# A change to a kernel

A Trainium2 kernel in raw Bass. Each change is traced through the code before it is run; then its result is given, and at the end why.

## The inputs

The reference program's inputs, by name, type and shape:

~~~text
L0_attn_x: float32 [1, 2048, 128]
L0_attn_in_proj_w: float32 [772, 128]
L0_attn_conv_w: float32 [512, 4]
L0_attn_conv_b: float32 [512]
L0_attn_dt_bias: float32 [4]
L0_attn_A_log: float32 [4]
L0_attn_D: float32 [4]
L0_attn_norm_w: float32 [256]
L0_attn_out_proj_w: float32 [128, 256]
L0_attn_ln_w: float32 [128]
L0_attn_ln_b: float32 [128]
L0_ffn_wqkv: float32 [2, 128, 1536]
L0_ffn_q_scale: float32 [2, 64]
L0_ffn_k_scale: float32 [2, 64]
L0_ffn_wo: float32 [2, 512, 128]
L0_ffn_ln_g: float32 [2, 128]
L0_ffn_ln_b: float32 [2, 128]
L0_ffn_w1: float32 [2, 128, 682]
L0_ffn_b1: float32 [2, 682]
L0_ffn_w2: float32 [2, 341, 128]
L0_ffn_b2: float32 [2, 128]
L1_attn_w_down_q: float32 [64, 128]
L1_attn_w_down_kv: float32 [64, 128]
L1_attn_w_up_q: float32 [1024, 64]
L1_attn_w_up_k: float32 [1024, 64]
L1_attn_w_up_v: float32 [1024, 64]
L1_attn_w_out: float32 [128, 1024]
L1_attn_ln_scale: float32 [128]
L1_attn_ln_bias: float32 [128]
L1_ffn_input_ids: int32 [2, 64]
L1_ffn_gate_w: float32 [16, 128]
L1_ffn_gate_b: float32 [16]
L1_ffn_w13: float32 [16, 128, 128]
L1_ffn_w2: float32 [16, 128, 64]
L1_ffn_w13_s: float32 [128, 128]
L1_ffn_w2_s: float32 [128, 64]
~~~

## The kernel

This version passes the check below. Parts that the changes do not touch are left out, as marked.

~~~python
import concourse.bass as bass
from concourse import mybir
from concourse.alu_op_type import AluOpType as ALU
from contextlib import ExitStack
import numpy as np
F32 = mybir.dt.float32
F32R = mybir.dt.float32r
BF16 = mybir.dt.bfloat16
ACT = mybir.ActivationFunctionType
AX = mybir.AxisListType
P = 128
D = 128
S = 2048
T = S // P
CH = 512
NC = S // CH
# ... lines 17 to 33 left out
    def sb(self, name, shape, dt=F32):
        return self.stack.enter_context(self.nc.sbuf_tensor(f"{self.name}.{name}", shape, dt))
# ... lines 36 to 45 left out
        def _(pool):
            for _, sem in Space.used:
                pool.sem_clear(sem)
# ... lines 49 to 56 left out
        order, var_ready, std_ready = sp.sem("order"), sp.sem("var"), sp.sem("std")
# ... lines 58 to 88 left out
                def _(pool):
                    nc.gpsimd.tensor_tensor(residual[:], residual[:], shift.unsqueeze(1).broadcast_to([P, T, D]),
                                            ALU.add).then_inc(shifted, 1)
            @block.scalar
            def _(act):
                act.wait_ge(eps_ready, 1)
                act.wait_ge(var_ready, 1)
                nc.scalar.activation(spread[:], moments[:, :, 1], ACT.Sqrt,
                                     bias=eps[:, 0:1]).then_inc(std_ready, 1)
HEADS_S, HEAD_S, STATE = 4, 64, 128
# ... lines 99 to 101 left out
    ident, upto, after, ones = const["ident"], const["upto"], const["after"], const["ones"]
# ... lines 103 to 108 left out
        rows = sp.sb("rows", [P, 3 * HEADS_S + 2 * D])
# ... lines 110 to 124 left out
            turn_done, xT_ready, pads = sa.sem("turn_done"), sa.sem("xT_ready"), sa.sem("pads")
# ... lines 126 to 129 left out
                def _(sync):
                    for dst, src in ((w_xbc, "w_xbc"), (w_zdt, "w_zdt"), (conv_w, "conv_w"), (conv_b, "conv_b"),
                                     (rows, "ss_rows"), (norm_w, "norm_w"), (w_out, "w_out_s")):
                        sync.dma_start(dst[:], dram[src]).then_inc(w_loaded, 16)
                @block.gpsimd
                def _(pool):
                    nc.gpsimd.memset(raw[:, :, 0:TAPS - 1], 0.0).then_inc(pads, 1)
# ... lines 137 to 188 left out
                def _(dve):
                    link = Chain(dve, order)
                    dve.wait_ge(pads, 1)
                    dve.wait_ge(w_loaded, 7 * 16)
                    for ct in range(4):
                        dve.wait_ge(raw_ready, NC * (ct + 1))
                        link(nc.vector.tensor_scalar(xbc[:, ct], raw[:, ct % 2, 0:S], conv_w[:, ct, 0:1], None,
                                                     ALU.mult))
                        for k in range(1, TAPS):
                            ins = nc.vector.scalar_tensor_tensor(out=xbc[:, ct], in0=raw[:, ct % 2, k:k + S],
                                                                 scalar=conv_w[:, ct, k:k + 1], in1=xbc[:, ct],
                                                                 op0=ALU.mult, op1=ALU.add)
                            if k < TAPS - 1:
                                link(ins)
                        ins.then_inc(conv_done, 1)
# ... lines 204 to 243 left out
                def _(act):
                    nc.scalar.activation(a_exp[:], a_log, ACT.Exp).then_inc(d_a, 1)
                    act.wait_ge(d_v, 1)
                    nc.scalar.activation(e[:], size[:], ACT.Exp, scale=-1.0).then_inc(d_a, 1)
                    act.wait_ge(d_v, 2)
                    nc.scalar.activation(lu[:], u[:], ACT.Ln).then_inc(d_a, 1)
                    act.wait_ge(sums_done, 1)
                    nc.scalar.activation(grow[:], sums[:, 0:3 * HT].rearrange("p (k n) -> p k n", k=3), ACT.Exp)\
                        .then_inc(grown, 1)
                @block.tensor
                def _(pe):
                    pe.wait_ge(d_v, 3)
                    flat = decay[:].rearrange("p t h -> p (t h)")
                    for k, mask in enumerate((upto, after, ones)):
                        ins = nc.tensor.matmul(sums[:, k * HT:(k + 1) * HT], mask[:], flat, start=True, stop=True)
                    ins.then_inc(sums_done, 1)
        grow_upto = grow[:, 0].rearrange("p (t h) -> p t h", h=HEADS_S)
        grow_all = grow[:, 2].rearrange("p (t h) -> p t h", h=HEADS_S)
        def per_head(ap, width=HEAD_S):
# ... lines 263 to 339 left out
                def _(act):
                    for c in range(T):
                        act.wait_ge(m["front"], c + 1)
                        if c >= 2:
                            act.wait_ge(m["st_done"], c - 1)
                            act.wait_ge(m["x_ready"], c - 1)
                        nc.scalar.activation(xb[:, c % 2], turned[:, c % 2, 0:3 * P], ACT.Copy)\
                            .then_inc(m["xb_ready"], 1)
                        if c >= 2:
                            act.wait_ge(m["mix_ready"], c - 1)
                        nc.scalar.activation(fade[:, c % 2], between[:, c % 2], ACT.Exp).then_inc(m["fade_ready"], 1)
# ... lines 351 to 389 left out
            total = sd.sb("total", [P, T])
# ... lines 391 to 395 left out
            m = {n: sd.sem(n) for n in ("turn_done", "yT_ready", "prod_done", "out_ready", "total_ready", "rms_ready",
                                        "order", "eps_ready", "sq")}
# ... lines 398 to 436 left out
                def _(dve):
                    nc.vector.memset(eps[:], EPS).then_inc(m["eps_ready"], 1)
                    dve.wait_ge(m["total_ready"], 1)
                    nc.vector.reciprocal(rms[:], rms[:]).then_inc(m["rms_ready"], 1)
                    dve.wait_ge(m["rms_ready"], 1)
                    for t in range(T):
                        dve.wait_ge(m["prod_done"], t + 1)
                        nc.vector.scalar_tensor_tensor(out=out_tok[:, t], in0=prod[:, t % 2, 0:D],
                                                       scalar=rms[:, t:t + 1], in1=x_tok[:, t], op0=ALU.mult,
                                                       op1=ALU.add).then_inc(m["out_ready"], 1)
# ... lines 447 to 450 left out
HEADS_L, HEAD_L, WINDOW = 8, 64, 64
# ... lines 452 to 467 left out
def project_qkv(nc, dram, const, tables, layer, src, wo, qkT, v, inverse):
    ident, plain_turns = const["ident"], tables["turns"]
    LAG = 3
    SLOTS = LAG + 1
    QK = 2 * INNER_L
    with Space(nc, f"lp{layer}") as s:
        wqkv = s.sb("wqkv", [P, 3 * INNER_L])
        rows = s.sb("rows", [P, 4 * HEAD_L])
# ... lines 476 to 479 left out
        crossed = s.sb("crossed", [P, 2, QK])
# ... lines 481 to 483 left out
        m = {n: s.sem(n) for n in ("turn_done", "low_ready", "high_ready", "zeroed", "qk_done", "v_done", "v_read",
                                   "square_ready", "summed", "clipped", "root_ready", "inverse_ready", "cos_done",
                                   "sin_done", "added", "scaled", "pairs_done", "q_taken", "k_taken", "turns_ready",
                                   "w_loaded", "rows_loaded", "wo_loaded")}
# ... lines 488 to 495 left out
        with nc.Block() as block:
            @block.sync
            def _(sync):
                sync.dma_start(wqkv[:], dram[f"wqkv{layer}"]).then_inc(m["w_loaded"], 16)
                sync.dma_start(rows[:], dram[f"lt_rows{layer}"]).then_inc(m["rows_loaded"], 16)
                sync.dma_start(wo[:], dram[f"wo{layer}"]).then_inc(m["wo_loaded"], 16)
                sync.wait_ge(m["wo_loaded"], 16)
# ... lines 503 to 618 left out
            def _(pool):
# ... lines 620 to 630 left out
                    nc.gpsimd.tensor_tensor(both, both, crossed[:, t % 2], ALU.add).then_inc(m["added"], 1)
                def scale_keys(t):
                    pool.wait_ge(m["inverse_ready"], t + 1)
                    pool.wait_ge(m["added"], t + 1)
                    keys = by_head(rotated[:, t % SLOTS])[:, 1]
# ... lines 636 to 642 left out
def attend_local(nc, const, layer, band, qkT, v, inverse, wo, src, dst):
    ident = const["ident"]
    HH = HEADS_L // 2
    U = 2 * T
    W = 2 * P
    SLOTS = 3
    with Space(nc, f"lt{layer}") as s:
        probs = s.sb("probs", [P, SLOTS, HH, W])
        before = s.sb("before", [P, 2, HH * P])
        own = s.sb("own", [P, 2, HH * P])
        most = s.sb("most", [P, 2, HH])
        bias = s.sb("bias", [P, 2, HH])
        total = s.sb("total", [P, SLOTS, HH])
# ... lines 656 to 665 left out
        with nc.Block() as block:
            @block.tensor
            def _(pe):
                def front(u):
                    t, half = divmod(u, 2)
# ... lines 671 to 676 left out
                    for k in range(2):
                        pair = 2 * half + k
                        for b in range(2):
                            bank = sim[:, u % 2, b]
                            rows = slice(b * 64, b * 64 + 64)
# ... lines 682 to 686 left out
                def turn(u):
# ... lines 688 to 695 left out
                def values(u):
                    t, half = divmod(u, 2)
# ... lines 698 to 701 left out
                    for k in range(2):
                        for b in range(2):
                            slot = slice((2 * b + k) * P, (2 * b + k + 1) * P)
                            head = half * HH + 2 * k + b
# ... lines 706 to 733 left out
            def _(pool):
                nc.gpsimd.memset(probs[:, :, :, 0:P], 0.0).then_inc(m["zeroed"], 1)
                for u in range(U):
                    slot = u % SLOTS
                    pool.wait_ge(m["recip_ready"], u + 1)
                    p = probs[:, slot, :, WINDOW:]
                    nc.gpsimd.tensor_tensor(p, p, total[:, slot].unsqueeze(2).broadcast_to([P, HH, KEYS]),
                                            ALU.mult).then_inc(m["probs_ready"], 1)
            @block.scalar
            def _(act):
                act.wait_ge(m["zeroed"], 1)
                def exps(u):
                    t, half = divmod(u, 2)
# ... lines 747 to 750 left out
                    for b in range(2):
                        for k in range(2):
                            slot = 2 * b + k
                            head = half * HH + 2 * k + b
# ... lines 755 to 761 left out
                for u in range(U + 2):
                    if u + 1 < U:
                        exps(u + 1)
                    if u >= 2:
                        t, half = divmod(u - 2, 2)
# ... lines 767 to 771 left out
            def _(dve):
                def biases(u):
                    dve.wait_ge(m["sim_done"], u + 1)
                    t, half = divmod(u, 2)
# ... lines 776 to 807 left out
                        nc.vector.tensor_tensor(dst[:, t], prod[:, 0:D], src[:, t], ALU.add).then_inc(m["added"], 1)
def feed_forward(nc, dram, const, tables, layer, x):
# ... lines 810 to 812 left out
    with Space(nc, f"ff{layer}") as sp:
# ... lines 814 to 828 left out
        with Space(nc, f"fp{layer}") as s:
# ... lines 830 to 833 left out
            m = {n: s.sem(n) for n in ("turn_done", "hT_ready", "a_done", "g_done", "gelu_ready", "hidden_ready",
                                       "prod_done", "added", "biased", "half_ready", "eps_set", "stats_ready",
                                       "var_ready", "std_ready", "recip_ready", "h_ready", "shift_done",
                                       "shift_taken")}
# ... lines 838 to 840 left out
            with nc.Block() as block:
                @block.sync
                def _(sync):
                    for d, n in ((norm, "ffn_norm"), (w1, "w1"), (b1, "b1"), (w2, "w2"), (b2, "b2")):
                        sync.dma_start(d[:], dram[f"{n}{layer}"]).then_inc(loaded, 16)
                @block.gpsimd
                def _(pool):
                    for g in range(NC):
                        tiles = slice(4 * g, 4 * g + 4)
                        nc.gpsimd.tensor_copy(h[:, tiles, 0:HALF], x[:, tiles, 0:HALF]).then_inc(m["half_ready"], 1)
                    pool.wait_ge(loaded, 5 * 16)
                    pool.wait_ge(m["shift_done"], NC)
                    pool.wait_ge(m["half_ready"], NC)
                    nc.gpsimd.tensor_tensor(x[:], x[:], b2[:].unsqueeze(1).broadcast_to([P, T, D]), ALU.add)\
                        .then_inc(m["biased"], 1)
                @block.tensor
                def _(pe):
                    def shift(g):
                        first = 1 if g == 0 else 0
# ... lines 860 to 862 left out
                    def turn(g):
# ... lines 864 to 925 left out
                def _(dve):
# ... lines 927 to 940 left out
                        nc.vector.reciprocal(spread[:, tiles], spread[:, tiles]).then_inc(m["recip_ready"], 1)
# ... lines 942 to 958 left out
                    def add(t):
                        dve.wait_ge(m["prod_done"], t + 1)
                        dve.wait_ge(m["biased"], 1)
                        nc.vector.tensor_tensor(x[:, t], x[:, t], prod[:, t % 2, 0:D], ALU.add).then_inc(m["added"], 1)
# ... lines 963 to 995 left out
                def _(sync):
                    sync.dma_start(band32[:], dram["band"]).then_inc(got, 16)
                    sync.dma_start(tables["turns"][:], dram["turns"]).then_inc(tables["loaded"], 16)
                @block.gpsimd
                def _(pool):
                    nc.gpsimd.memset(tables["moved"][:, 0:1], 0.0)
                    nc.gpsimd.memset(tables["moved"][:, P + 1:], 0.0)
                    nc.gpsimd.tensor_copy(tables["moved"][:, 1:P + 1], const["ident"][:])
                @block.vector
                def _(dve):
                    dve.wait_ge(got, 16)
                    nc.vector.tensor_copy(tables["band"][:], band32[:])
# ... lines 1008 to 1012 left out
            def _(dve):
                nc.vector.tensor_tensor(x[:], x[:], cur[:], ALU.add)
    normalise(nc, "n1", x, x)
HEADS_G, HEAD_G, LATENT = 16, 64, 64
PAIRS_G = HEADS_G // 2
QW = 4 * P
UNITS = HEADS_G * NC
RT = 4
QH = QW // 2
# ... lines 1022 to 1025 left out
def latent_attention(nc, dram, const, x, acc):
# ... lines 1027 to 1030 left out
    with Space(nc, "g") as sp:
# ... lines 1032 to 1036 left out
        with Space(nc, "ga") as s:
# ... lines 1038 to 1048 left out
            with nc.Block() as block:
                @block.sync
                def _(sync):
                    for d, n in ((norm, "g_norm"), (w_down, "w_down"), (w_v, "w_v"), (w_o, "w_o")):
                        sync.dma_start(d[:], dram[n]).then_inc(m["loaded"], 16)
                    sync.dma_start(waves[:], dram["g_waves"]).then_inc(waves_loaded, 16)
                @block.tensor
                def _(pe):
                    for g in range(NC):
# ... lines 1058 to 1061 left out
                        ins.then_inc(m["turn_done"], 1)
                    pe.wait_ge(m["loaded"], 4 * 16)
                    for c_ in range(NC):
                        pe.wait_ge(m["hT_ready"], c_ + 1)
                        if c_ >= 2:
                            pe.wait_ge(m["c_ready"], c_ - 1)
                        nc.tensor.matmul(down[:, c_ % 2], w_down[:], hT[:, c_ * CH:(c_ + 1) * CH], start=True,
# ... lines 1069 to 1073 left out
                    for k in range(2):
                        if k:
                            pe.wait_ge(m["copied"], 2)
                        for h in range(8 * k, 8 * k + 8):
                            rows = slice(h % 2 * 64, h % 2 * 64 + 64)
                            at = h // 2 % 4
                            for half in range(2):
                                ins = nc.tensor.matmul(m_ps[half * 64:half * 64 + 64, h % 2, at * P:(at + 1) * P],
                                                       w_v[rows, h // 2], w_o[rows, h // 2], start=True, stop=True)
                        ins.then_inc(m["m_done"], 1)
                @block.vector
                def _(dve):
                    dve.wait_ge(m["loaded"], 4 * 16)
                    for g in range(NC):
                        dve.wait_ge(m["turn_done"], g + 1)
                        nc.vector.tensor_scalar(hT[:, g * CH:(g + 1) * CH], turned[:, g % 2], norm[:, 0:1],
                                                norm[:, 1:2], ALU.mult, ALU.add).then_inc(m["hT_ready"], 1)
                    dve.wait_ge(m["turn_done"], NC)
                    nc.vector.tensor_scalar(acc[:], x[:], 2.0, None, ALU.mult).then_inc(m["doubled"], 1)
                    for c_ in range(NC):
                        cols = slice(c_ * CH, (c_ + 1) * CH)
                        dve.wait_ge(m["down_done"], c_ + 1)
                        nc.vector.tensor_scalar(c[0:64, cols], down[0:64, c_ % 2], 0.125, None, ALU.mult)
                        nc.vector.tensor_copy(c[64:P, cols], down[64:P, c_ % 2]).then_inc(m["c_ready"], 1)
                    dve.wait_ge(m["v_done"], 1)
                    dve.wait_ge(m["doubled"], 1)
                    nc.vector.tensor_copy(values[:, 0:NEAR].rearrange("p t c -> p (t c)"), v_ps[:, 0])
                    nc.vector.tensor_copy(raw[:, 0], v_ps[:, 1])
                    by_head = mixers[:, 2:].rearrange("p (g h) n -> p h g n", h=2)
                    for k in range(2):
                        dve.wait_ge(m["m_done"], k + 1)
                        for h in range(2):
                            nc.vector.tensor_copy(by_head[:, h, 4 * k:4 * k + 4],
                                                  m_ps[:, h].rearrange("p (g n) -> p g n", n=D)).then_inc(m["copied"], 1)
# ... lines 1108 to 1126 stand in the diff
        bounce = nc.dram_tensor("bounce", (2 * RT, P * 4 * RUN), F32).ap()
        score = sp.ps("score", [P, 4, CH])
        turned = sp.ps("turned", [P, CH])
# ... lines 1130 to 1141 stand in the diff
        PIECES = 2 * NC
# ... lines 1143 to 1166 stand in the diff
                load_w(sync, 0, 0)
                load_w(sync, 1, 1)
                for k in range(4):
                    sync.dma_start(values[k:P:4, NEAR:].rearrange("p t c -> p (t c)"), raw[32 * k:32 * k + 32, 0])\
                        .then_inc(m["values_set"], 16)
                sync.wait_ge(m["values_set"], 64)
                sync.wait_ge(m["zeroed"], 1)
                for w in range(2):
                    for r in range(RT):
                        sync.dma_start(far[:, w, 4 * r:4 * r + 4], near[:].rearrange("p a t n -> p (a t n)")
# ... lines 1177 to 1203 stand in the diff
            @block.tensor
            def _(pe):
                pe.wait_ge(w_loaded[0], 16)
                for n in range(PIECES):
                    kind, c_ = n % 2, n // 2
                    for swap in range(2):
                        use = 2 * n + swap
                        if use >= 4:
# ... lines 1212 to 1233 stand in the diff
                        nc.vector.tensor_tensor(dst[:, n % 2].rearrange("p (a n) -> p a n", a=2),
# ... lines 1235 to 1257 stand in the diff
                    ins = projected(side[:, kind, swap * QH:(swap + 1) * QH], turn, kind, swap,
                                    slice(at * QH, (at + 1) * QH))
# ... lines 1260 to 1266 stand in the diff
            for k, t in enumerate(tiles):
                ins = nc.tensor.transpose(turned[:, k * P:(k + 1) * P], probs[:, r % 2, t * P:(t + 1) * P], ident[:])
            ins.then_inc(m["turn_done"], 1)
        def copy_tiles(act, w, r, tiles):
# ... lines 1271 to 1281 stand in the diff
            for k in range(2):
                nc.scalar.activation(probs[:, slot, k * 2 * CH:(k + 1) * 2 * CH],
                                     score[:, 2 * k:2 * k + 2].rearrange("p b n -> p (b n)"), ACT.Exp,
                                     bias=bias[:, slot:slot + 1],
                                     accum_out=sums[:, w, r, k:k + 1]).then_inc(m["exp_done"], 1)
        def mix(pe, w, tiles):
            for t in tiles:
                half = slice(t % 2 * 64, t % 2 * 64 + 64)
                if t < NEAR:
                    out, moving = mix_ps[half], near[:, w, t]
                else:
                    out, moving = mix_ps[half].rearrange("p (a n) -> p a n", n=32), far[:, w, :, t - NEAR]
                ins = nc.tensor.matmul(out, values[:, t], moving, start=(t < 2), stop=(t >= T - 2))
            if T - 1 in tiles:
                ins.then_inc(m["mix_done"], 1)
            elif tiles[0] < NEAR:
                ins.then_inc(m["near_read"], 1)
        def take_mixed(act, count):
            act.wait_ge(m["mix_done"], count)
            nc.scalar.activation(mixed[:], mix_ps[:], ACT.Copy).then_inc(m["mixed_ready"], 1)
        def output(pe, mixer):
            for r in range(RT):
                ins = nc.tensor.matmul(side[:, 0, r * D:(r + 1) * D], mixed[:, r * P:(r + 1) * P], mixer, start=True,
                                       stop=True)
            ins.then_inc(m["out_full"], 1)
        def take_output(act, U):
            act.wait_ge(m["out_full"], U + 1)
            act.wait_ge(m["added"], U + 1)
            nc.scalar.activation(scaled[:], side[:, 0], ACT.Copy).then_inc(m["out_taken"], 1)
        def add_output(pool, w, chunk, U):
            a = acc[:, 4 * chunk:4 * chunk + 4].rearrange("p t d -> p (t d)")
            pool.wait_ge(m["out_taken"], U + 1)
            pool.wait_ge(m["recip_ready"], U + 1)
            parts = scaled[:].rearrange("p (r d) -> p r d", d=D)
            nc.gpsimd.tensor_tensor(parts, parts, recip[:, w].unsqueeze(2).broadcast_to([P, RT, D]), ALU.mult)\
                .then_inc(m["rescaled"], 1)
            pool.wait_ge(m["rescaled"], U + 1)
            pool.wait_ge(m["added"], U + 1)
            nc.gpsimd.tensor_tensor(a, a, scaled[:], ALU.add).then_inc(m["added"], 1)
        def reciprocals(dve, w, U):
            dve.wait_ge(m["added"], U + 2)
            nc.vector.tensor_tensor(recip[:, w], sums[:, w, :, 0], sums[:, w, :, 1], ALU.add)\
                .then_inc(m["sums_added"], 1)
            dve.wait_ge(m["sums_added"], U + 1)
            nc.vector.reciprocal(recip[:, w], recip[:, w]).then_inc(m["recip_ready"], 1)
        def turn_blocks(dve, r, G):
            dve.wait_ge(m["exp_done"], 2 * G + 2)
            dve.wait_ge(written[r % 2], 8 * (G - r % 2) + 16)
            nc.vector.transpose(blocks[:, r % 2].rearrange("p j t c -> p t j c"),
                                probs[:, r % 2, NEAR * P:].rearrange("p (t j a) -> p t j a", j=4, a=32))\
                .then_inc(m["blocks_turned"], 1)
        def write_blocks(sync, w, r, G):
            sync.wait_ge(m["blocks_turned"], G + 2)
            sync.dma_start(bounce[4 * w + r].rearrange("(p x) -> p x", p=P),
                           blocks[:, r % 2].rearrange("p j t c -> p (j t c)")).then_inc(written[r % 2], 16)
        def read_blocks(sync, w, r, G):
# ... lines 1338 to 1364 stand in the diff
            def _(sync):
                with sync.Fori(0, PAIRS_G // 2) as i:
                    for turn in range(2):
                        g = 2 * i + turn
                        for j in range(NC):
                            for w in range(2):
                                U = 8 * g + 2 * j + w
# ... lines 1372 to 1379 stand in the diff
                                read_blocks(sync, w, 1, G + 1)
                                if j == 0 and w == 0:
                                    sync.wait_ge(m["piece_full"], 2 * H + 2)
                                    load_w(sync, turn, g + 2)
# ... lines 1384 to 1422 stand in the diff
                        g = 2 * i + turn
                        for j in range(NC):
                            for w in range(2):
# ... lines 1426 to 1446 stand in the diff
                                        pe.wait_ge(m["piece_taken"], 2 * (8 * g + 2 * j) + (4 if w else 1))
                                        pe.wait_ge(m["mixed_ready"], U + 1)
                                        slot = 2 * (2 * i + turn + (j + 2 + w) // NC) + 1 - w
                                        output(pe, mixers[:, bass.ds(slot, 1)].rearrange("p a n -> p (a n)"))
                                    if r == 1:
                                        pe.wait_ge(landed[w], 64 * (4 * g + j + 1))
                                    if r == 3:
                                        pe.wait_ge(m["mixed_ready"], U + 2)
                                        pe.wait_ge(m["near_copied"], 8 * U + 1)
                                    mix(pe, w if r < 3 else 1 - w, MIXED_AT[r])
                                    pe.wait_ge(m["near_copied"], 2 * G + 2)
                                    turn_tiles(pe, r, range(4, 8))
                                    if w == 0 and r == 1:
                                        pe.wait_ge(w_loaded[1 - turn], 16 * (i + 1 + turn))
                                        pe.wait_ge(m["out_taken"], U + 1)
                                        pieces(pe, 1 - turn, 2 * j)
                                    if w == 0 and r == 3:
                                        pe.wait_ge(m["piece_taken"], 2 * (8 * g + 2 * j) + 3)
                                        pieces(pe, 1 - turn, 2 * j + 1)
                pe.wait_ge(m["piece_taken"], 2 * UNITS + 1)
                pe.wait_ge(m["mixed_ready"], UNITS + 1)
                output(pe, mixers[:, HEADS_G + 1])
                pe.wait_ge(landed[0], 64 * (4 * PAIRS_G + 1))
                mix(pe, 0, range(4, T))
                pe.wait_ge(m["mixed_ready"], UNITS + 2)
                pe.wait_ge(m["near_copied"], 8 * UNITS + 1)
                pe.wait_ge(landed[1], 64 * (4 * PAIRS_G + 1))
                mix(pe, 1, range(T))
                pe.wait_ge(m["out_taken"], UNITS + 1)
                output(pe, mixers[:, HEADS_G])
                pe.wait_ge(m["mixed_ready"], UNITS + 3)
                pe.wait_ge(m["out_taken"], UNITS + 2)
                output(pe, mixers[:, HEADS_G + 1])
            @block.vector
            def _(dve):
                dve.sem_inc(m["recip_ready"], 2)
                dve.sem_inc(m["blocks_turned"], 1)
                row_max(dve, 0, 0)
                with dve.Fori(0, PAIRS_G // 2) as i:
                    for turn in range(2):
                        g = 2 * i + turn
                        for j in range(NC):
                            for w in range(2):
                                U = 8 * g + 2 * j + w
                                for r in range(RT):
# ... lines 1492 to 1498 left out
            def _(act):
                act.sem_inc(m["near_copied"], 1)
                act.sem_inc(m["mixed_ready"], 1)
                act.sem_inc(m["piece_taken"], 1)
                exps(act, 0, 0, 0, 1)
                with act.Fori(0, PAIRS_G // 2) as i:
                    for turn in range(2):
                        g = 2 * i + turn
                        for j in range(NC):
                            for w in range(2):
                                U = 8 * g + 2 * j + w
                                H = 8 * g + 2 * j
# ... lines 1511 to 1540 left out
EXPERTS, TOP, HID_E = 16, 4, 64
ROUTE = 2.5
GROUPS = EXPERTS // 2 + 1
def experts(nc, dram, const, x):
    ident = const["ident"]
    E = EXPERTS
    with Space(nc, "e") as sp:
# ... lines 1548 to 1553 left out
        copy = sp.sb("copy", [64, EXPERTS // 2, P], F32R)
        w_loaded = sp.sem("w_loaded")
        with Space(nc, "ea") as s:
            router = s.sb("router", [P, E])
            rows = s.sb("rows", [P, E])
# ... lines 1559 to 1561 left out
            score = s.sb("score", [P, T, E])
# ... lines 1563 to 1566 left out
            total = s.sb("total", [P, T])
# ... lines 1568 to 1575 left out
                def _(sync):
                    for d, n in ((router, "router"), (rows, "router_bias"), (lower, "lower"), (copy32, "head_copy")):
                        sync.dma_start(d[:], dram[n]).then_inc(m["loaded"], 16)
                    for d, n in ((w_gate, "w_gate"), (w_up, "w_up_e"), (w_down, "w_down_e")):
                        sync.dma_start(d[:], dram[n]).then_inc(w_loaded, 16)
# ... lines 1581 to 1600 left out
                def _(act):
                    for g in range(NC):
                        act.wait_ge(m["turn_done"], g + 1)
                        nc.scalar.activation(xT[:, g * CH:(g + 1) * CH], turned[:, g % 2], ACT.Copy)\
                            .then_inc(m["xT_ready"], 1)
                    act.wait_ge(m["score_done"], 1)
                    nc.scalar.activation(score[:].rearrange("p t e -> p (t e)"), score_ps[:, 0:T * E], ACT.Sigmoid)\
                        .then_inc(m["score_ready"], 1)
                @block.gpsimd
                def _(pool):
                    nc.gpsimd.memset(comb[:], 0.0).then_inc(m["zeroed"], 1)
# ... lines 1612 to 1642 left out
                    nc.vector.tensor_copy(parts[:], combT[:]).then_inc(m["high_ready"], 1)
                    dve.wait_ge(m["high_ready"], 1)
                    nc.vector.tensor_tensor(parts[32:64], combT[32:64], parts[32:64].bitcast(F32), ALU.subtract)
        with Space(nc, "eb") as s:
# ... lines 1647 to 1654 left out
            with nc.Block() as block:
                @block.tensor
                def _(pe):
                    pe.wait_ge(w_loaded, 3 * 16)
                    def up(n):
                        c, g = divmod(n, GROUPS)
                        cols = slice(c * CH, (c + 1) * CH)
# ... lines 1662 to 1684 left out
                def _(act):
                    for n in range(NC * GROUPS):
                        act.wait_ge(m["g_done"], n + 1)
                        if n >= 2:
                            act.wait_ge(m["mult_done"], n - 1)
                        nc.scalar.activation(gated[:, n % 2], g_ps[:, n % 2], ACT.Silu).then_inc(m["silu_ready"], 1)
                @block.vector
                def _(dve):
# ... lines 1693 to 1708 left out
                    def add(t):
                        dve.wait_ge(m["prod_done"], t + 1)
                        nc.vector.tensor_tensor(x[:, t], x[:, t], prod[:, t % 2, 0:D], ALU.add).then_inc(m["added"], 1)
# ... lines 1712 to 1730 left out
            def _(sync):
                sync.dma_start(x_tok[:], dram["x"].rearrange("(t p) d -> p t d", p=P)).then_inc(const["x_loaded"], 16)
                for n in ("ident", "upto", "after"):
                    sync.dma_start(const[n][:], dram[n]).then_inc(const["loaded"], 16)
            @block.vector
            def _(dve):
                nc.vector.memset(const["ones"][:], 1.0)
                dve.wait_ge(const["loaded"], const["count"])
                nc.vector.tensor_copy(const["ident16"][:], const["ident"][:])
# ... lines 1740 to 1751 left out
                def _(sync):
                    sync.dma_start(out.rearrange("(t p) d -> p t d", p=P), last[:]).then_inc(stored, 16)
                    sync.wait_ge(stored, 16)
def _layout(i):
    f = {k: np.asarray(v) for k, v in i.items()}
    a = {}
    def rows(*vs):
# ... lines 1759 to 1773 left out
    half = np.arange(0, HEAD_L, 2, dtype=np.float32)
# ... lines 1775 to 1808 left out
    order = np.r_[0:HEAD_G:2, 1:HEAD_G:2]
# ... lines 1810 to 1846 left out
~~~

## The check

Each version is built for the chip and then run in the instruction-level simulator with its race detector on. The run must end, and the outputs must be finite and agree with the reference within bounds. A version can fail by a data race, a semaphore race, a deadlock, NaN or inf, wrong values, a read of memory that it has not written, or a refusal by the build. The simulator fills memory that was never written with NaN and refuses most reads of bytes that still belong to an earlier tile.

## Change 1, to the kernel above

~~~diff
--- before.py
+++ after.py
@@ -1108,19 +1108,16 @@
                 @block.gpsimd
                 def _(pool):
                     nc.gpsimd.memset(mixers[:, 0:2], 0.0)
-        keys = sp.sb("keys", [P, 2, 2, S], F32R)
-        q_pair = sp.sb("q_pair", [P, 2, S], F32R)
-        q_unit = sp.sb("q_unit", [P, 2, 2, QW], F32R)
+        keys = sp.sb("keys", [P, 2, 2, S // 2])
+        queries = sp.sb("queries", [P, 2, 2, S])
         w_up = sp.sb("w_up", [P, 2, 2 * P])
-        k_part = sp.sb("k_part", [P, 2, QH], F32R)
         probs = sp.sb("probs", [P, 2, S])
         near = sp.sb("near", [P, 2, NEAR, QW])
         far = sp.sb("far", [P, 2, RT * 4, FAR, 32])
         blocks = sp.sb("blocks", [P, 2, 4, FAR, 32])
-        most = sp.sb("most", [P, 2, 4])
+        most = sp.sb("most", [P, 2, 2])
         bias = sp.sb("bias", [P, 2])
         sums = sp.sb("sums", [P, 2, RT, 2])
-        zero = sp.sb("zero", [P, 1])
         recip = sp.sb("recip", [P, 2, RT])
         mixed = sp.sb("mixed", [P, QW])
         scaled = sp.sb("scaled", [P, RT * D])
@@ -1130,12 +1127,10 @@
         mix_ps = sp.ps("mix_ps", [P, CH])
         side = sp.ps("side", [P, 2, CH])
         m = {n: sp.sem("m_" + n) for n in
-             ("w_loaded0", "w_loaded1", "first_full", "first_free", "roped", "high_ready", "low_ready", "k_loaded",
-              "q_loaded0", "q_loaded1", "score_done", "maxes", "bias_ready", "exp_done", "turn_done", "near_copied",
-              "blocks_turned", "written0", "written1", "landed0", "landed1", "mix_done", "mixed_ready", "out_full",
-              "out_taken", "added", "piece_full", "piece_taken", "raw_free", "order", "sums_added", "recip_ready",
-              "near_read", "zeroed", "values_set", "rescaled")}
-        q_loaded = [m["q_loaded0"], m["q_loaded1"]]
+             ("w_loaded0", "w_loaded1", "first_full", "first_free", "k_first", "q_first", "score_done", "maxes",
+              "bias_ready", "exp_done", "turn_done", "near_copied", "blocks_turned", "written0", "written1", "landed0",
+              "landed1", "mix_done", "mixed_ready", "out_full", "out_taken", "added", "piece_full", "piece_taken",
+              "parts_ready", "order", "sums_added", "recip_ready", "near_read", "zeroed", "values_set", "rescaled")}
         w_loaded = [m["w_loaded0"], m["w_loaded1"]]
         written = [m["written0"], m["written1"]]
         landed = [m["landed0"], m["landed1"]]
@@ -1143,24 +1138,19 @@
         def projected(out, turn, kind, swap, cols):
             rows = (slice(64, P), slice(0, 64))[kind]
             return nc.tensor.matmul(out, w_up[rows, turn, swap * P:(swap + 1) * P], c[rows, cols], start=True, stop=True)
-        def send_keys(sync, turn, at, half):
-            sync.wait_ge(m["low_ready"], PIECES + 2 * half + 1)
-            cols = slice(at * QH, (at + 1) * QH)
-            for head in range(2):
-                for part in range(2):
-                    sync.dma_start(keys[part * 64:(part + 1) * 64, turn, head, cols].bitcast(F32),
-                                   k_part[head * 64:(head + 1) * 64, part].bitcast(F32)).then_inc(m["k_loaded"], 16)
-        def send_q(sync, head, chunk):
-            for half in range(2):
-                sync.dma_start(q_unit[half * 64:(half + 1) * 64, head].bitcast(F32),
-                               q_pair[head * 64:(head + 1) * 64, :, chunk * QW:(chunk + 1) * QW].bitcast(F32))\
-                    .then_inc(q_loaded[head], 16)
+        def place_keys(engine, turn, head, at, width, first, second):
+            block, inside = divmod(at * width, CH)
+            cols = slice(block // 2 * CH + inside, block // 2 * CH + inside + width)
+            return engine.tensor_tensor(keys[block % 2 * 64:block % 2 * 64 + 64, turn, head, cols],
+                                        first[head * 64:head * 64 + 64], second[head * 64:head * 64 + 64], ALU.add)
+        def place_queries(engine, turn, head, half, at, width, first, second):
+            return engine.tensor_tensor(queries[half * 64:half * 64 + 64, turn, head, at * width:(at + 1) * width],
+                                        first[head * 64:head * 64 + 64], second[head * 64:head * 64 + 64], ALU.add)
         def load_w(sync, turn, pair):
             sync.dma_start(w_up[:, turn], dram["w_up"][bass.ds(pair, 1), :, :].rearrange("a p n -> (a p) n"))\
                 .then_inc(w_loaded[turn], 16)
         cos_part = probs[:, 0, 0:2 * CH].rearrange("p (a n) -> p a n", a=2)
         sin_part = probs[:, 1, 0:2 * CH].rearrange("p (a n) -> p a n", a=2)
-        k_first = probs[:, :, 2 * CH:].bitcast(F32R)
         with nc.Block() as block:
             @block.sync
             def _(sync):
@@ -1177,27 +1167,21 @@
                                        [:, 0:4 * RUN]).then_inc(landed[w], 16)
                     sync.dma_start(bounce[w].rearrange("(p x) -> p x", p=P), near[:].rearrange("p a t n -> p (a t n)")
                                    [:, 0:4 * RUN]).then_inc(written[w], 16)
-                for c_ in range(NC):
-                    sync.wait_ge(m["low_ready"], 2 * c_ + 1)
-                    for head in range(2):
-                        for part in range(2):
-                            sync.dma_start(keys[part * 64:(part + 1) * 64, 0, head, c_ * CH:(c_ + 1) * CH].bitcast(F32),
-                                           k_first[head * 64:(head + 1) * 64, part, c_ % 2 * CH:(c_ % 2 + 1) * CH]
-                                           .bitcast(F32)).then_inc(m["k_loaded"], 16)
-                sync.wait_ge(m["low_ready"], PIECES)
-                for w in range(2):
-                    send_q(sync, w, 0)
                 for w in range(2):
                     sync.wait_ge(landed[w], 64)
                     sync.wait_ge(written[w], 16)
             @block.gpsimd
             def _(pool):
                 nc.gpsimd.memset(near[:], 0.0).then_inc(m["zeroed"], 1)
-                for n in range(PIECES):
-                    pool.wait_ge(m["first_free"], 2 * n + 2)
-                    nc.gpsimd.tensor_tensor(cos_part[:, n % 2], cos_part[:, n % 2], sin_part[:, n % 2], ALU.add)\
-                        .then_inc(m["roped"], 1)
-                nc.gpsimd.memset(zero[:], 0.0)
+                for c_ in range(NC):
+                    pool.wait_ge(m["first_free"], 4 * c_ + 4)
+                    for crossed in range(2):
+                        pool.wait_ge(m["zeroed"], 1 + 4 * c_ + 2 * crossed)
+                        for head in range(2):
+                            place_queries(nc.gpsimd, 0, head, head ^ crossed, c_, CH, cos_part[:, 1], sin_part[:, 1])\
+                                .then_inc(m["zeroed"], 1)
+                    pool.wait_ge(m["zeroed"], 5 + 4 * c_)
+                    pool.sem_inc(m["q_first"], 1)
                 nc.gpsimd.memset(mixed[:], 0.0)
                 nc.gpsimd.memset(sums[:], 1.0)
                 nc.gpsimd.memset(recip[:], 1.0)
@@ -1212,22 +1196,13 @@
                             pe.wait_ge(m["first_free"], use - 3)
                         projected(score[:, use % 4], 0, kind, swap, slice(c_ * CH, (c_ + 1) * CH))\
                             .then_inc(m["first_full"], 1)
-            def first_part(n, part):
-                kind, c_ = n % 2, n // 2
-                if kind:
-                    return q_pair[:, part, c_ * CH:(c_ + 1) * CH]
-                return k_first[:, part, c_ % 2 * CH:(c_ % 2 + 1) * CH]
             @block.vector
             def _(dve):
-                def rest(n):
-                    dve.wait_ge(m["high_ready"], n + 1)
-                    nc.vector.tensor_tensor(first_part(n, 1), cos_part[:, n % 2], first_part(n, 0).bitcast(F32),
-                                            ALU.subtract).then_inc(m["low_ready"], 1)
                 dve.wait_ge(waves_loaded, 16)
                 for n in range(PIECES):
-                    c_ = n // 2
-                    if n >= 2:
-                        dve.wait_ge(m["low_ready"], n - 1)
+                    kind, c_ = n % 2, n // 2
+                    if c_:
+                        dve.wait_ge((m["k_first"], m["q_first"])[kind], c_)
                     for swap, dst in enumerate((cos_part, sin_part)):
                         use = 2 * n + swap
                         dve.wait_ge(m["first_full"], use + 1)
@@ -1235,23 +1210,18 @@
                                                 score[:, use % 4].rearrange("p (a n) -> p a n", a=2),
                                                 waves[:, 2 * c_:2 * c_ + 2, swap], ALU.mult)\
                             .then_inc(m["first_free"], 1)
-                    if n:
-                        rest(n - 1)
-                rest(PIECES - 1)
-            @block.scalar
-            def _(act):
-                for n in range(PIECES):
-                    kind, c_ = n % 2, n // 2
-                    act.wait_ge(m["roped"], n + 1)
-                    if kind == 0 and c_:
-                        act.wait_ge(m["k_loaded"], 64 * c_)
-                    nc.scalar.activation(first_part(n, 0), cos_part[:, n % 2], ACT.Copy)\
-                        .then_inc(m["high_ready"], 1)
-        def score_banks(pe, banks, q, k_of):
-            for b in banks:
-                for part in range(2):
-                    ins = nc.tensor.matmul(score[:, b], q[:, part], k_of(b), start=(part == 0), stop=(part == 1))
-                ins.then_inc(m["score_done"], 1)
+                    if kind == 0:
+                        dve.wait_ge(m["first_free"], 2 * n + 2)
+                        for head in range(2):
+                            ins = place_keys(nc.vector, 0, head, c_, CH, cos_part[:, 0], sin_part[:, 0])
+                        ins.then_inc(m["k_first"], 1)
+        def score_pair(pe, pair, turn, head, chunk, r):
+            cols = slice(chunk * QW + r * P, chunk * QW + (r + 1) * P)
+            for odd in range(2):
+                rows = slice(odd * 64, odd * 64 + 64)
+                nc.tensor.matmul(score[:, 2 * pair + odd], queries[rows, turn, head, cols],
+                                 keys[rows, turn, head, pair * CH:(pair + 1) * CH], start=True, stop=True)\
+                    .then_inc(m["score_done"], 1)
         def pieces(pe, turn, at):
             for swap in range(2):
                 for kind in range(2):
@@ -1260,7 +1230,7 @@
                     if swap:
                         ins.then_inc(m["piece_full"], 1)
         def take_piece(act, half, kind):
-            act.wait_ge(m["raw_free"], 2 * half + 1 + kind)
+            act.wait_ge(m["parts_ready"], 2 * half + 1 + kind)
             act.wait_ge(m["piece_full"], 2 * half + 1 + kind)
             nc.scalar.activation(raw[:, kind], side[:, kind], ACT.Copy).then_inc(m["piece_taken"], 1)
         def turn_tiles(pe, r, tiles):
@@ -1271,11 +1241,11 @@
             nc.scalar.activation(near[:, w, tiles, r * P:(r + 1) * P], turned[:].rearrange("p (t n) -> p t n", n=P),
                                  ACT.Copy).then_inc(m["near_copied"], 1)
         def row_max(dve, slot, before):
-            for k in range(4):
-                dve.wait_ge(m["score_done"], 4 * before + k + 1)
-                nc.vector.tensor_reduce(most[:, slot, k:k + 1], score[:, k], AX.X, ALU.max, negate=True)\
-                    .then_inc(m["maxes"], 1)
-            dve.wait_ge(m["maxes"], 4 * before + 4)
+            for k in range(2):
+                dve.wait_ge(m["score_done"], 4 * before + 2 * k + 2)
+                nc.vector.tensor_reduce(most[:, slot, k:k + 1], score[:, 2 * k:2 * k + 2].rearrange("p b n -> p (b n)"),
+                                        AX.X, ALU.max, negate=True).then_inc(m["maxes"], 1)
+            dve.wait_ge(m["maxes"], 2 * before + 2)
             nc.vector.tensor_reduce(bias[:, slot:slot + 1], most[:, slot], AX.X, ALU.min).then_inc(m["bias_ready"], 1)
         def exps(act, slot, w, r, count):
             act.wait_ge(m["bias_ready"], count)
@@ -1338,27 +1308,25 @@
             sync.wait_ge(written[r % 2], 8 * (G - r % 2) + 32)
             sync.dma_start(far[:, w, 4 * r:4 * r + 4].rearrange("p i t c -> p i (t c)"),
                            bounce[4 * w + r].rearrange("(i p x) -> p i x", i=4, p=P)).then_inc(landed[w], 16)
-        def make_parts(pool, g, j, at, half, kind):
-            n = 3 * (2 * half + kind)
+        def make_parts(pool, turn, at, half, kind):
             both = raw[:, kind]
-            total = both[:, 0:QH]
+            first, second = both[:, 0:QH], both[:, QH:]
+            n = 8 * half + 3 * kind
             pool.wait_ge(m["piece_taken"], 2 * half + 2 + kind)
             nc.gpsimd.tensor_tensor(both, both, waves[:, at].rearrange("p s n -> p (s n)"), ALU.mult)\
                 .then_inc(m["order"], 1)
             pool.wait_ge(m["order"], n + 1)
-            nc.gpsimd.tensor_tensor(total, total, both[:, QH:], ALU.add).then_inc(m["order"], 1)
-            pool.wait_ge(m["order"], n + 2)
             if kind == 0:
-                high, low = k_part[:, 0], k_part[:, 1]
-                pool.wait_ge(m["k_loaded"], 256 + 64 * half)
+                for head in range(2):
+                    place_keys(nc.gpsimd, turn, head, at, QH, first, second).then_inc(m["order"], 1)
+                    pool.wait_ge(m["order"], n + 2 + head)
             else:
-                high, low = (q_pair[:, part, at * QH:(at + 1) * QH] for part in range(2))
-                pool.wait_ge(q_loaded[1], 32 * (4 * g + j + 1))
-            nc.gpsimd.tensor_tensor(high, total, zero[:].broadcast_to([P, QH]), ALU.add).then_inc(m["order"], 1)
-            pool.wait_ge(m["order"], n + 3)
-            nc.gpsimd.tensor_tensor(low, total, high.bitcast(F32), ALU.subtract).then_inc(m["low_ready"], 1)
-            pool.wait_ge(m["low_ready"], PIECES + 2 * half + 1 + kind)
-            pool.sem_inc(m["raw_free"], 1)
+                for crossed in range(2):
+                    for head in range(2):
+                        place_queries(nc.gpsimd, turn, head, head ^ crossed, at, QH, first, second)\
+                            .then_inc(m["order"], 1)
+                    pool.wait_ge(m["order"], n + 3 + 2 * crossed)
+            pool.sem_inc(m["parts_ready"], 1)
         MIXED_AT = (range(4, 8), range(8, 12), range(12, T), range(0, 4))
         with nc.Block() as block:
             @block.sync
@@ -1372,8 +1340,6 @@
                                 G, H = 4 * U, 8 * g + 2 * j
                                 sync.wait_ge(landed[w], 64 * (4 * g + j + 1))
                                 write_blocks(sync, w, 0, G)
-                                if w == 1:
-                                    send_keys(sync, 1 - turn, 2 * j + 1, H + 1)
                                 write_blocks(sync, w, 1, G + 1)
                                 sync.wait_ge(m["mix_done"], U + 1)
                                 read_blocks(sync, w, 0, G)
@@ -1384,39 +1350,32 @@
                                 write_blocks(sync, w, 2, G + 2)
                                 read_blocks(sync, w, 2, G + 2)
                                 write_blocks(sync, w, 3, G + 3)
-                                if w == 0:
-                                    send_keys(sync, 1 - turn, 2 * j, H)
-                                sync.wait_ge(m["score_done"], 16 * U + 16)
-                                send_q(sync, w, (j + 1) % NC)
                                 read_blocks(sync, w, 3, G + 3)
                 for w in range(2):
-                    sync.wait_ge(q_loaded[w], 32 * (4 * PAIRS_G + 1))
                     sync.wait_ge(w_loaded[w], 16 * (PAIRS_G // 2 + 1))
-                sync.wait_ge(m["k_loaded"], 256 + 64 * UNITS)
             @block.gpsimd
             def _(pool):
                 pool.sem_inc(m["added"], 1)
-                pool.sem_inc(m["raw_free"], 2)
+                pool.sem_inc(m["parts_ready"], 2)
                 with pool.Fori(0, PAIRS_G // 2) as i:
                     for turn in range(2):
                         g = 2 * i + turn
                         for j in range(NC):
                             H = 8 * g + 2 * j
                             add_output(pool, 1, (j + 2) % NC, H)
-                            make_parts(pool, g, j, 2 * j, H, 0)
-                            make_parts(pool, g, j, 2 * j, H, 1)
-                            make_parts(pool, g, j, 2 * j + 1, H + 1, 0)
+                            make_parts(pool, 1 - turn, 2 * j, H, 0)
+                            make_parts(pool, 1 - turn, 2 * j, H, 1)
+                            make_parts(pool, 1 - turn, 2 * j + 1, H + 1, 0)
                             add_output(pool, 0, (j + 3) % NC, H + 1)
-                            make_parts(pool, g, j, 2 * j + 1, H + 1, 1)
+                            make_parts(pool, 1 - turn, 2 * j + 1, H + 1, 1)
                 add_output(pool, 1, 2, UNITS)
                 add_output(pool, 0, 3, UNITS + 1)
                 add_output(pool, 1, 3, UNITS + 2)
                 pool.wait_ge(m["added"], UNITS + 4)
             @block.tensor
             def _(pe):
-                pe.wait_ge(q_loaded[0], 32)
-                pe.wait_ge(m["k_loaded"], 256)
-                score_banks(pe, range(4), q_unit[:, 0, :, 0:P], lambda b: keys[:, 0, 0, b * CH:(b + 1) * CH])
+                for k in range(2):
+                    score_pair(pe, k, 0, 0, 0, 0)
                 mix(pe, 0, range(0, 4))
                 with pe.Fori(0, PAIRS_G // 2) as i:
                     for turn in range(2):
@@ -1426,21 +1385,16 @@
                                 U = 8 * g + 2 * j + w
                                 for r in range(RT):
                                     G = 4 * U + r
-                                    head, on = w, turn
-                                    if r < RT - 1:
-                                        q = q_unit[:, w, :, (r + 1) * P:(r + 2) * P]
-                                    else:
-                                        head = 1 - w
-                                        q = q_unit[:, head, :, 0:P]
-                                        pe.wait_ge(q_loaded[head], 32 * (4 * g + j + 1 + w))
+                                    on, head, chunk, at = turn, w, j, r + 1
+                                    if r == RT - 1:
+                                        head, chunk, at = 1 - w, (j + w) % NC, 0
                                         if w == 1 and j == NC - 1:
                                             on = 1 - turn
-                                            pe.wait_ge(m["k_loaded"], 256 + 512 * (g + 1))
-                                    k_of = lambda b: keys[:, on, head, b * CH:(b + 1) * CH]
+                                            pe.wait_ge(m["parts_ready"], 16 * (g + 1) + 2)
                                     pe.wait_ge(m["exp_done"], 2 * G + 1)
-                                    score_banks(pe, (0, 1), q, k_of)
+                                    score_pair(pe, 0, on, head, chunk, at)
                                     pe.wait_ge(m["exp_done"], 2 * G + 2)
-                                    score_banks(pe, (2, 3), q, k_of)
+                                    score_pair(pe, 1, on, head, chunk, at)
                                     pe.wait_ge(m["near_copied"], 2 * G + 1)
                                     turn_tiles(pe, r, range(0, 4))
                                     if r == 0:
~~~

### Trace

**Step 1. Hunks in order.**
- Tiles: `keys` becomes fp32 `[P, 2, 2, S // 2]`. `queries` `[P, 2, 2, S]` is new. `q_pair`, `q_unit`, `k_part`, `zero` go. `most` shrinks to two columns.
- Semaphores: `k_first`, `q_first`, `parts_ready` come. `roped`, `high_ready`, `low_ready`, `k_loaded`, `q_loaded*`, `raw_free` go.
- Helpers: `place_keys` and `place_queries` add two products and shift partitions; `send_keys` and `send_q` go.
- First block: the DMAs of keys and queries and the scalar body go. Pool places queries, Vector places keys.
- `score_pair` replaces `score_banks`: K is 64, one matmul per bank.
- `take_piece` and `row_max` get new counts.
- `make_parts` places directly and counts eight `order` steps per half.
- Main block: sync loses the sends and one `score_done` wait. PE loses its load waits and gains a `parts_ready` wait.

**Step 2. Space and operands.** The old score operands took 32 + 16 + 8 + 2 KiB per partition; the new ones take 16 + 32 KiB. Space shrinks. Each score matmul has stationary `queries[rows, ...]` [64, 128] and moving `keys[rows, ...]` [64, 512], both fp32 and both from partition 0 or 64. The output is one 2 KiB bank. In `place_*`, both inputs start at `head * 64` and only the output may start elsewhere. The Trainium skill's Vector page concerns inputs in different quadrants; these share one, so that hang cannot arise. For Pool, the skill gives no rule against an output on other partitions than the inputs; that remains a small doubt.

**Step 3. Does the key layout match its reader?** First block, c_ = 0..3, width 512: blocks 0, 1, 2, 3 go to rows 0, 64, 0, 64 and columns 0, 0, 512, 512. In `make_parts`, width 256 with at = 3 gives block 1, inside 256: rows 64, columns 256–511. At = 7 gives block 3, rows 64, columns 768–1023. The reader uses `keys[rows, turn, head, pair * CH:(pair + 1) * CH]` into bank `2 * pair + odd`, so bank 3 gets block 3. For queries, `head ^ crossed` gives halves 0, 1 and then 1, 0, so each head stands in both row halves. Every element read has a writer.

**Step 4. First-block waits.** `use = 2n + swap`; after n = 2c_ + 1, `first_free` reaches 4c_ + 4, which is Pool's wait. Vector waits for `2 * n + 2` before its key adds, covering its own products. `zeroed` runs: memset 1; c_ = 0 waits 1, adds two to reach 3, waits 3, adds two to reach 5, waits 5. At c_ = 3 the final wait is 17, and 1 + 16 = 17.

Can placements meet sync's `wait_ge(m["zeroed"], 1)` in place of the memset? Pool's own first `wait_ge(m["zeroed"], 1)` holds them behind it.

Overwriting: n = 2 waits `k_first` 1, raised by the second of two in-order key adds. n = 3 waits `q_first` 1, which Pool raises after `zeroed` 5. Vector at n = 7 waits `q_first` 3, needing `first_free` 12 from n = 5. No cycle shows. PE waits `use - 3`, as the bank reuse requires.

**Step 5. Start of the main block.** PE no longer waits before `score_pair(pe, k, 0, 0, 0, 0)`. The former waits covered DMAs; now the producers are engine instructions of the preceding block. The block's boundary separates them, and sync ends the first block by waiting for `landed` and `written`, its remaining DMAs.

**Step 6. `order` and `parts_ready` counts.** Half 0, kind 0: n = 0, multiply to 1, head 0 to 2, head 1 to 3. Kind 1: n = 3, multiply to 4, crossed 0 to 6 (`n + 3`), crossed 1 to 8 (`n + 5`). Half 1 starts at 8. At half 63 the base is 504 and the end 512. All agree. The Pool page warns that consecutive Pool instructions are no barrier between cores. Every placement that reads the product waits for it, and the final wait covers all reads before `sem_inc`.

`parts_ready` starts at 2. `take_piece(half, kind)` waits `2 * half + 1 + kind`, reached by the make of `(half - 1, kind)`: 2 + 2(half − 1) + kind + 1 is the same number. So `raw[:, kind]` is free when refilled.

**Step 7. Score indices in the loop.** For w = 0, r = 0: head 0, chunk j, at 1. For w = 0, r = 3: head 1, chunk j, at 0. For w = 1, j = 0, r = 3: head 0, chunk 1. For w = 1, j = 3, r = 3: head 0, chunk 0, `on = 1 - turn`, after `parts_ready` 16(g + 1) + 2. With g = 0 that is 18: 2 plus sixteen makes. With g = 7 it is 130 = 2 + 128. Exactly all parts of the next pair are required.

**Step 8. Can parts overwrite operands still being read?** Pair g fills `1 - turn`. Pair g − 1 last reads that set at j = 3, w = 1, r = 2, since r = 3 already switches. Pool's first fill in pair g waits `piece_taken`, which follows `pieces(pe, 1 - turn, 2 * j)` at w = 0, r = 1, later on PE. Matmuls complete in program order by the skill, so these reads are finished.

**Step 9. Does the new PE wait deadlock?** The old wait needed only the last key part; the new one also needs query part (H + 1, 1). Its piece is issued at w = 0, r = 3. Pool first runs `add_output(..., H + 1)`, which needs `out_taken` H + 2 from the output at w = 1, r = 0, already issued, and `recip_ready` H + 2, met by the two initial increments and earlier units. The scalar take of that piece is in lines left out. If it came after the copy of transposes at w = 1, r = 3, PE and Scalar would wait on each other. The printed waits narrow it: (H + 1, 0) must be taken before the output at w = 1, r = 0 (`piece_taken` 2H + 4), and (H + 1, 1) only by the next w = 0, r = 0. The place is not visible; Pool's order suggests soon after `take_output`.

**Step 10. Maxima and PSUM.** Each `score_pair` raises `score_done` twice; `row_max` waits `4 * before + 2` and `+ 4`, reads two banks, and `maxes` ends at `2 * before + 2`. While it reads banks 0–1, PE writes 2–3. PE rewrites a pair only after `exp_done`, which follows both maxima through the bias. The PSUM page warns of different row tiles in one bank: even banks always take rows 0–63 and odd banks 64–127, so two tiles never share one.

**Step 11. Removed `score_done` wait on sync.** It stood before `send_q` and `read_blocks(..., 3, ...)`. The latter's `far` hazard is closed by the earlier `sync.wait_ge(m["mix_done"], U + 1)`, and its source by its own `written` wait. `H` remains defined for `load_w`. No printed line uses a removed name.

**Step 12. Forecast.** Nothing printed leads to a certain fault. The riskiest new access is PE's read of the next pair's operands, closed by `pe.wait_ge(m["parts_ready"], 16 * (g + 1) + 2)`. That line is also the chief remaining risk, as a deadlock through the hidden scalar order; the partition-shifting Pool add is second. The version is expected to pass.

Verdict before the run: it passes the check (chance of passing: 77 in 100).

### Result

The version passed the check. It also gave the right result on a Trainium2 chip.

## Why change 1 passed

A near version failed with a data race:

~~~text
RaceCondition: Serialization hazard (Pool instruction with Q7 core 4 writing SBUF partitions 64-79 then Pool instruction with Q7 core 0 writing SBUF partitions 64-79): the earlier instruction is Pool instruction #225 and engine Pool is only synchronized with Pool instructions through #224 when the current instruction issues; two Q7 cores both reading, or both writing, the same 16 SBUF partitions at the same time can corrupt data and hang the Pool engine (seen on trn2 hardware). Make the Pool engine wait for the earlier instruction's completion before it issues the current one.
Earlier instruction:
[cut]
~~~

From that version to this one:

~~~diff
--- before.py
+++ after.py
@@ -1176,8 +1176,11 @@
                 for c_ in range(NC):
                     pool.wait_ge(m["first_free"], 4 * c_ + 4)
-                    for head in range(2):
-                        for half in range(2):
-                            ins = place_queries(nc.gpsimd, 0, head, half, c_, CH, cos_part[:, 1], sin_part[:, 1])
-                    ins.then_inc(m["q_first"], 1)
+                    for crossed in range(2):
+                        pool.wait_ge(m["zeroed"], 1 + 4 * c_ + 2 * crossed)
+                        for head in range(2):
+                            place_queries(nc.gpsimd, 0, head, head ^ crossed, c_, CH, cos_part[:, 1], sin_part[:, 1])\
+                                .then_inc(m["zeroed"], 1)
+                    pool.wait_ge(m["zeroed"], 5 + 4 * c_)
+                    pool.sem_inc(m["q_first"], 1)
                 nc.gpsimd.memset(mixed[:], 0.0)
                 nc.gpsimd.memset(sums[:], 1.0)
@@ -1309,15 +1312,20 @@
             both = raw[:, kind]
             first, second = both[:, 0:QH], both[:, QH:]
+            n = 8 * half + 3 * kind
             pool.wait_ge(m["piece_taken"], 2 * half + 2 + kind)
             nc.gpsimd.tensor_tensor(both, both, waves[:, at].rearrange("p s n -> p (s n)"), ALU.mult)\
                 .then_inc(m["order"], 1)
-            pool.wait_ge(m["order"], 2 * half + 1 + kind)
-            for head in range(2):
-                if kind == 0:
-                    ins = place_keys(nc.gpsimd, turn, head, at, QH, first, second)
-                else:
-                    for copy in range(2):
-                        ins = place_queries(nc.gpsimd, turn, head, copy, at, QH, first, second)
-            ins.then_inc(m["parts_ready"], 1)
+            pool.wait_ge(m["order"], n + 1)
+            if kind == 0:
+                for head in range(2):
+                    place_keys(nc.gpsimd, turn, head, at, QH, first, second).then_inc(m["order"], 1)
+                    pool.wait_ge(m["order"], n + 2 + head)
+            else:
+                for crossed in range(2):
+                    for head in range(2):
+                        place_queries(nc.gpsimd, turn, head, head ^ crossed, at, QH, first, second)\
+                            .then_inc(m["order"], 1)
+                    pool.wait_ge(m["order"], n + 3 + 2 * crossed)
+            pool.sem_inc(m["parts_ready"], 1)
         MIXED_AT = (range(4, 8), range(8, 12), range(12, T), range(0, 4))
         with nc.Block() as block:
~~~

The easiest place to break is Pool's first partition-shifted add. The message's rule, with cores counted from an operand's start partition, decides the case: two Q7 cores may not both read, or both write, the same 16 SBUF partitions unordered. The Pool page adds that consecutive instructions are no barrier.

`nc.gpsimd.memset(near[:], 0.0)` covers 128 partitions, so core 4 writes 64-79. `place_queries` with half 1 starts its output at 64, so core 0 writes 64-79, though into another buffer. In the near version only `first_free` stood between them, and Vector raises that, so the memset could still run. The message's "core 4 writing" then "core 0 writing" fits this pair; #225 is likely that memset.

Here `pool.wait_ge(m["zeroed"], 1 + 4 * c_ + 2 * crossed)` is 1 at the start, so the memset has completed. The reverse order is closed as well: `5 + 4 * c_` reaches 17 before `memset(mixed[:], 0.0)`. In `make_parts`, `n + 1` covers the 128-partition multiply, and `n + 3` or `n + 5` drains the placements before the next full-width instruction. The near version also lacked those exit waits; that fault was not run.

The trace in hindsight. The forecast was right, but the trace examined the real risk only in part. Step 4's `zeroed` recount (1, 3, 5, up to 17) holds the deciding wait, yet it was tested against sync. Step 6 cited the missing barrier for data dependence only, not for two cores sharing partitions of unrelated buffers.

Step 5: "its remaining DMAs" is false. `load_w(sync, 1, 1)` is not among them; PE's `w_loaded[1 - turn]` wait of 16 covers it later.

Step 10: "even banks always take rows 0–63" is false outside the main block. `projected` with use 0 puts rows 64 to 127 into bank 0, at an earlier, ordered time.

Step 1: that `take_piece` gets a new count is false. Its wait keeps `2 * half + 1 + kind`, and only the semaphore changes, from `raw_free` to `parts_ready`.

Step 9 rested on left-out scalar lines; the result settles that deadlock doubt, and step 2's doubt over the shifted add.

To carry over. When Pool instructions shift partitions by starting operands at 64, count Q7 cores from each operand's start and check for a completion wait both after and before neighbouring 128-partition Pool instructions, even on unrelated buffers.
